# A change to a kernel

A Trainium2 kernel in raw Bass. Each change is traced through the code before it is run; then its result is given, and at the end why.

## The inputs

From the reference program:

~~~python
kernel_name = 'mk_rec_standalone_d1_rec_r8_a6f00c'
_drawn_inputs = setup_inputs
def setup_inputs(seed: int=0):
    np.random.seed(seed)
    _w = jnp.asarray
    def _rec_inputs():
        import jax
        import jax.numpy as jnp
        _rk = jax.random.key(seed)
        r_sequence_ids = jax.random.randint(jax.random.fold_in(_rk, 1), (1024, 200), 35, 109962, jnp.int32)
        return r_sequence_ids
    r_sequence_ids = _rec_inputs()
    def _L0_rec_setup():
        import jax, jax.numpy as jnp
        import numpy as np
        N_ITEMS = 12500
        HIDDEN = 512
        BATCH = 64
        SEQ = 200
        key = jax.random.key(seed)
        k1, k2, k3 = jax.random.split(key, 3)
        sequence_ids = jax.random.randint(k1, (BATCH, SEQ), 0, 13750, dtype=jnp.int64 if jax.config.jax_enable_x64 else jnp.int32)
        emb_table = jax.random.normal(k2, (N_ITEMS, HIDDEN), dtype=jnp.float32) * 0.02
        proj_w = jax.random.normal(k3, (HIDDEN, N_ITEMS), dtype=jnp.float32) * 0.02
        proj_b = jnp.zeros((N_ITEMS,), dtype=jnp.float32)
        return {'sequence_ids': sequence_ids, 'emb_table': emb_table, 'proj_w': proj_w, 'proj_b': proj_b}
    _L0_rec_all = _L0_rec_setup()
    _L0_rec_in = {k: v for k, v in _L0_rec_all.items() if k in ('emb_table', 'proj_w', 'proj_b')}
    del _L0_rec_all
    return {'r_sequence_ids': r_sequence_ids, 'L0_rec_emb_table': _L0_rec_in['emb_table'], 'L0_rec_proj_w': _L0_rec_in['proj_w'], 'L0_rec_proj_b': _L0_rec_in['proj_b']}
def setup_inputs(seed=0):
    import zlib
    import numpy as np
    out = dict(_drawn_inputs(seed))
    spreads = {'L0_rec_proj_b': (0.0, 0.1)}
    factors = {'L0_rec_emb_table': 2.918, 'L0_rec_proj_w': 2.914}
    for name, (base, spread) in spreads.items():
        noise = np.random.default_rng([zlib.crc32(name.encode()), seed]).standard_normal(out[name].shape)
        drawn = base * np.exp(spread * noise) if base else spread * noise
        out[name] = jnp.asarray(drawn.astype(out[name].dtype))
    for name, factor in factors.items():
        out[name] = (out[name] * factor).astype(out[name].dtype)
    return out
~~~

## The kernel

This version passes the check below. Lines that stand in the diff are not repeated here, as marked.

~~~python
import concourse.bass as bass
# ... lines 2 to 8 stand in the diff
    P = 128
    USERS, SEQ = ids.shape
    ITEMS, HID = table.shape
    TILES = USERS // P
    K = HID // P
# ... lines 14 to 20 stand in the diff
    REST = SORTED - FAST
    REST_AT = 18
# ... lines 23 to 29 stand in the diff
    MORE = -(-(SEQ - FAST) // TOP)
    KEY_OPS = 4
    SORT_OPS = KEY_OPS + 2 * ROUNDS
# ... lines 33 to 41 stand in the diff
    for q in range(LOADS):
        for t in range(1, TILES):
            if JOIN[t] == q:
                steps += [(x, t, 1) for x in range(start[t], q)]
        here = [t for t in range(TILES) if JOIN[t] <= q < start[t] + NB]
        steps.append((q, here[0], len(here)))
    units = [(q, first + m) for q, first, n in steps for m in range(n)]
    UNITS = len(units)
    assert UNITS == TILES * NB
    first_unit = [min(r for r, (x, _) in enumerate(units) if x == q) for q in range(LOADS)]
    last_unit = [max(r for r, (x, _) in enumerate(units) if x == q) for q in range(LOADS)]
    joined = [min(r for r, (_, x) in enumerate(units) if x == t) for t in range(TILES)]
    stores, at = [], 0
    for q, first, n in steps:
# ... lines 56 to 64 stand in the diff
    out_view = out.rearrange("(m p) n -> p m n", p=P)
    ids_view = ids.rearrange("(m p) s -> p m s", p=P)
    bias_view = bias.rearrange("(b n) -> b n", n=BW)
    ctx = ExitStack()
    with ctx:
        def sb(name, shape, dt):
            return ctx.enter_context(nc.sbuf_tensor(name, shape, dt))
        def sem(name):
            return ctx.enter_context(nc.semaphore(name))
        ids_sb = sb("ids_sb", [P, TILES, SEQ], I32)
        shift = sb("shift", [P, SEQ], F32)
        key = sb("key", [P, SEQ], F32)
        top = sb("top", [P, TILES, SORTED], F32)
        index = sb("index", [P, TILES, SORTED], U32)
        count = sb("count", [P, TILES], F32)
# ... lines 80 to 86 stand in the diff
        rounds_f = sb("rounds_f", [1, 2 * TILES], F32)
        need = sb("need", [1, 2 * TILES], I32)
        many = sb("many", [P, 2 * TILES], BF16)
        fits = sb("fits", [P, TILES], F32)
        misses = sb("misses", [P, TILES], F32)
        rest = sb("rest", [P, TILES], BF16)
        before = sb("before", [P, TILES], F32)
# ... lines 94 to 104 stand in the diff
        value = sb("value", [P, 1], F32)
        rest_index = sb("rest_index", [P, TILES], U32)
        rest_rows = sb("rest_rows", [P, HID], F32)
        rest_mean = sb("rest_mean", [P, HID], F32)
        rows = sb("rows", [P, ROWS, HID], F32)
        mean = sb("mean", [P, HID], F32)
        ident = sb("ident", [P, P], F32)
        mean_hi = sb("mean_hi", [P, TILES, K * P], F32R)
        mean_lo = sb("mean_lo", [P, TILES, K * P], F32R)
        fb_key = sb("fb_key", [P, SEQ + AGAIN], F32)
        fb_top = sb("fb_top", [P, TOP], F32)
        fb_index = sb("fb_index", [P, TOP], U32)
        fb_rows = sb("fb_rows", [P, BACK, HID], F32)
        w_raw = sb("w_raw", [P, RAW, K, BW], F32)
        w_hi = sb("w_hi", [P, SPLIT, K, BW], F32R)
# ... lines 120 to 126 stand in the diff
        overs = sums[0:1]
        s_ids0 = sem("first_ids_loaded")
        s_ids = sem("ids_loaded")
        s_const = sem("constants_set")
        s_ident = sem("identity_built")
        s_sort = sem("sort_steps")
        s_index = sem("index_ready")
        s_totals = sem("totals_summed")
        s_before = sem("places_summed")
        s_select = sem("select_steps")
        s_listed = sem("rests_listed")
        s_placed = sem("places_ready")
        s_slot = sem("slot_steps")
        s_rest_index = sem("rest_index_ready")
        s_rest_zeroed = sem("rest_rows_zeroed")
        s_rest_rows = sem("rest_rows_gathered")
        s_rest = sem("rests_summed")
        s_rest_mean = sem("rest_means_ready")
# ... lines 145 to 151 stand in the diff
        s_cleared = sem("sums_cleared")
        s_mean = sem("means_ready")
        s_turned = sem("means_turned")
        s_mean_hi = sem("mean_hi_ready")
        s_mean_lo = sem("mean_lo_ready")
        s_fb = [sem(f"branch_steps{t}") for t in range(TILES)]
        s_fb_go = sem("branch_index_ready")
        s_fb_rows = sem("branch_rows_gathered")
        s_pool_passed = sem("pool_passed")
        s_dve_passed = sem("dve_passed")
        s_raw = [sem(f"w_loaded{i}") for i in range(RAW)]
        s_bias = [sem(f"bias_loaded{i}") for i in range(BIAS)]
# ... lines 164 to 199 stand in the diff
                        store(g)
# ... lines 201 to 209 stand in the diff
        def _(pool):
            def alone():
                pool.sem_inc(s_pool_passed, 1)
            pool.memset(ident[:], 0.0).then_inc(s_ident, 1)
            pool.wait_ge(s_ident, 1)
# ... lines 215 to 221 stand in the diff
            pool.affine_select(out=earlier[:], in_=ones_b[:], compare_op=ALU.is_ge, fill=0.0, base=-1,
                               pattern=[[1, P]], channel_multiplier=-1).then_inc(s_ident, 1)
            def gather(dst, column):
                return pool.indirect_dma_start(
                    out=dst, out_offset=None, in_=table,
                    in_offset=bass.IndirectOffsetOnAxis(ap=column, axis=0),
                    bounds_check=ITEMS - 1, oob_is_err=False)
            for t in range(TILES):
                for j in range(FAST):
# ... lines 231 to 250 stand in the diff
                            alone()
                            for c in range(BACK):
                                gather(fb_rows[:, c], fb_index[:, BACK * turn + c:BACK * turn + c + 1]).then_inc(
                                    s_fb_rows, 16)
# ... lines 255 to 269 stand in the diff
                act.wait_ge(s_raw[q % RAW], 16 * (q // RAW + 1))
                nc.scalar.activation(w_hi[:, q % SPLIT], w_raw[:, q % RAW], ACT.Copy).then_inc(s_w_hi, 1)
# ... lines 272 to 281 stand in the diff
            def rest_share(t):
                if t < ON_PE:
                    act.wait_ge(s_added, FAST * (t + 1))
                else:
                    act.wait_ge(s_rest, t + 1)
# ... lines 287 to 326 stand in the diff
                dve.sem_inc(s_dve_passed, 1)
            def keys(dst, t, step, at):
                dve.tensor_scalar(shift[:], ids_sb[:, t], 0.0, float(ITEMS), ALU.is_lt, ALU.mult).then_inc(step, 1)
                dve.wait_ge(step, at + 1)
                dve.tensor_tensor(dst, shift[:], ids_sb[:, t], ALU.add).then_inc(step, 1)
                dve.wait_ge(step, at + 2)
                dve.tensor_scalar(dst, dst, 0.0, -1.0, ALU.max, ALU.mult).then_inc(step, 1)
                dve.wait_ge(step, at + 3)
                dve.tensor_scalar(dst, dst, float(ITEMS), 0.0, ALU.add, ALU.max).then_inc(step, 1)
                dve.wait_ge(step, at + 4)
            def sort(t, r):
                at = SORT_OPS * t
                if r == 0:
                    keys(key[:], t, s_sort, at)
                eight = top[:, t, TOP * r:TOP * (r + 1)]
                dve.max(eight, key[:]).then_inc(s_sort, 1)
                dve.wait_ge(s_sort, at + KEY_OPS + 2 * r + 1)
                dve.tensor_scalar(index[:, t, TOP * r:TOP * (r + 1)], eight, -1.0, float(ITEMS),
                                  ALU.mult, ALU.add).then_inc(s_index, 1)
# ... lines 346 to 353 stand in the diff
                        dve.max(fb_top[:], fb_key[:, 0:SEQ]).then_inc(s_fb[t], 1)
                        dve.wait_ge(s_fb[t], at + 2 * r + 1)
                        dve.match_replace(fb_key[:, 0:SEQ], fb_top[:], fb_key[:, 0:SEQ], -1.0).then_inc(s_fb[t], 1)
                        dve.wait_ge(s_fb[t], at + 2 * r + 2)
                    at += 2 * (LISTED // TOP) + 1
                    dve.tensor_copy(fb_key[:, SEQ:], fb_top[:, TOP - AGAIN:]).then_inc(s_fb[t], 1)
                    dve.wait_ge(s_fb[t], at)
                    per_round = 2 * TURNS + 2
                    with dve.Fori(0, rounds) as r:
                        step = per_round * r + at
                        dve.max(fb_top[:], fb_key[:]).then_inc(s_fb[t], 1)
                        dve.wait_ge(s_fb[t], step + 1)
                        alone()
                        dve.match_replace(fb_key[:], fb_top[:], fb_key[:], -1.0).then_inc(s_fb[t], 1)
                        dve.tensor_scalar(fb_index[:], fb_top[:], -1.0, float(ITEMS), ALU.mult, ALU.add)
                        for turn in range(TURNS):
                            dve.memset(fb_rows[:], 0.0).then_inc(s_fb_go, 1)
                            done = TURNS * (rounds_before + r) + (turn + 1)
                            dve.wait_ge(s_fb_rows, 16 * BACK * done)
                            for c in range(BACK):
                                dve.tensor_tensor(sums[:], sums[:], fb_rows[:, c], ALU.add).then_inc(s_fb[t], 1)
                                dve.wait_ge(s_fb[t], step + (2 + BACK * turn + c + 1))
                            alone()
            def add_column(c):
                t, j = divmod(c, FAST)
# ... lines 379 to 388 stand in the diff
                dve.tensor_scalar(select[:], slots[:], through[:, t:t + 1], None, ALU.is_lt).then_inc(s_select, 1)
                dve.wait_ge(s_select, 2 * t + 1)
                dve.scalar_tensor_tensor(select[:], slots[:], before[:, t:t + 1], select[:], ALU.is_ge,
                                         ALU.mult).then_inc(s_select, 1)
            def fill_slots(t):
                dve.wait_ge(s_listed, t + 1)
                dve.tensor_scalar(rank[:], turned[:, PLACE:PLACE + 1], -1.0, own_slot[:], ALU.mult, ALU.add).then_inc(s_slot, 1)
                dve.wait_ge(s_slot, 3 * t + 1)
                dve.scalar_tensor_tensor(chosen[:], slots[:, 0:REST], rank[:], turned[:, VALUES:VALUES + REST],
                                         ALU.is_equal, ALU.mult).then_inc(s_slot, 1)
                dve.wait_ge(s_slot, 3 * t + 2)
                dve.tensor_reduce(value[:], chosen[:], AX.X, ALU.add).then_inc(s_slot, 1)
                dve.wait_ge(s_slot, 3 * t + 3)
                dve.tensor_scalar(rest_index[:, t:t + 1], value[:], -1.0, float(ITEMS),
                                  ALU.mult, ALU.add).then_inc(s_rest_index, 1)
            def mean_of(t):
                if t >= ON_PE:
                    dve.wait_ge(s_summed, FAST * (t + 1 - ON_PE))
                else:
                    if t:
                        dve.wait_ge(s_mean, t)
                    dve.memset(sums[:], 0.0).then_inc(s_cleared, 1)
                    dve.wait_ge(s_cleared, t + 1)
                add_further(t)
                if t:
                    dve.wait_ge(s_turned, t)
                dve.wait_ge(s_rest_mean, t + 1)
                dve.scalar_tensor_tensor(mean[:], sums[:], inv_count[:, t:t + 1], rest_mean[:], ALU.mult,
                                         ALU.add).then_inc(s_mean, 1)
            def mean_low(t):
                dve.wait_ge(s_mean_hi, t + 1)
                dve.tensor_tensor(mean_lo[:, t], turned[:], mean_hi[:, t].bitcast(F32), ALU.subtract).then_inc(
                    s_mean_lo, 1)
            def w_low(q):
                dve.wait_ge(s_w_hi, q + 1)
                half = K // 2
                dve.tensor_tensor(w_lo[:, q % SPLIT, 0:half], w_raw[:, q % RAW, 0:half],
                                  w_hi[:, q % SPLIT, 0:half].bitcast(F32), ALU.subtract)
                dve.tensor_tensor(w_lo[:, q % SPLIT, half:], w_raw[:, q % RAW, half:],
                                  w_hi[:, q % SPLIT, half:].bitcast(F32), ALU.subtract).then_inc(s_w_lo, 1)
# ... lines 429 to 443 stand in the diff
            dve.wait_ge(s_ids, 16)
            dve.tensor_scalar(valid, ids_sb[:], float(ITEMS), None, ALU.is_lt).then_inc(s_count, 1)
            dve.wait_ge(s_count, 1)
            dve.tensor_reduce(count[:], valid, AX.X, ALU.add).then_inc(s_count, 1)
            dve.wait_ge(s_count, 2)
            dve.tensor_scalar(many[:, 0:TILES], count[:], -float(FAST), 0.0, ALU.add, ALU.max).then_inc(s_count, 1)
# ... lines 450 to 459 stand in the diff
            dve.wait_ge(s_totals, 1)
            dve.tensor_scalar(misses[:], turned[:, TOTALS + TILES:TOTALS + 2 * TILES], 0.5, None, ALU.is_lt).then_inc(s_count, 1)
            dve.wait_ge(s_count, 8)
            dve.scalar_tensor_tensor(fits[:], turned[:, TOTALS:TOTALS + TILES], P + 0.5, misses[:], ALU.is_lt,
                                     ALU.mult).then_inc(s_count, 1)
            dve.wait_ge(s_count, 9)
            dve.tensor_tensor(rest[:], many[:, 0:TILES], fits[:], ALU.mult).then_inc(s_count, 1)
            dve.tensor_scalar(misses[:], fits[:], -1.0, 1.0, ALU.mult, ALU.add).then_inc(s_count, 1)
            dve.wait_ge(s_overs, 1)
            dve.tensor_scalar(hit[:].rearrange("o t r -> o (t r)"), overs[0:1, 0:TILES * MORE], 1.0, None,
                              ALU.min).then_inc(s_count, 1)
            dve.wait_ge(s_before, 1)
            dve.tensor_copy(before[:], turned[:, BEFORE:BEFORE + TILES]).then_inc(s_count, 1)
            dve.wait_ge(s_count, 13)
            dve.tensor_tensor(through[:], before[:], rest[:], ALU.add).then_inc(s_count, 1)
            dve.wait_ge(s_count, 14)
            choose(0)
# ... lines 477 to 483 stand in the diff
                dve.tensor_reduce(rounds_f[:, t:t + 1], hit[:, 0:t].rearrange("o t r -> o (t r)"), AX.X, ALU.add)
            dve.tensor_reduce(rounds_f[:, TILES:], hit[:], AX.X, ALU.add).then_inc(s_count, 1)
            dve.wait_ge(s_count, 16)
            dve.tensor_copy(need[:], rounds_f[:]).then_inc(s_need, 1)
            dve.wait_ge(s_need, 1)
            w_low(1)
            for r in range(ROUNDS):
                sort(1, r)
            w_low(2)
            choose(1)
            for r in range(ROUNDS):
                sort(2, r)
# ... lines 496 to 509 stand in the diff
                        w_low(q)
                for c in range(FAST * ON_PE, COLS):
# ... lines 512 to 525 stand in the diff
                pe.wait_ge(s_mean, t + 1)
                if t:
                    pe.wait_ge(s_mean_lo, t)
                for k in range(K):
                    last = nc.tensor.transpose(turned[:, k * P:(k + 1) * P], mean[:, k * P:(k + 1) * P], ident[:])
                last.then_inc(s_turned, 1)
            def list_rest(t):
                pe.wait_ge(s_select, 2 * t + 2)
                if t:
                    pe.wait_ge(s_mean_lo, t)
                nc.tensor.transpose(turned[:, 0:P], select[:], ident[:])
                nc.tensor.matmul(turned[:, VALUES:VALUES + REST], select[:], top[:, t, FAST:SORTED], start=True, stop=True)
                nc.tensor.matmul(turned[:, PLACE:PLACE + 1], select[:], before[:, t:t + 1],
                                 start=True, stop=True).then_inc(s_listed, 1)
            def sum_rest(t, start, stop):
                pe.wait_ge(s_placed, t + 1)
                pe.wait_ge(s_rest_rows, 16 * (t + 1))
                nc.tensor.matmul(turned[:], placed[:, t % PLACED], rest_rows[:], start=start, stop=stop).then_inc(s_rest, 1)
            def sum_column(c):
                t, j = divmod(c, FAST)
                if j == 0:
                    pe.wait_ge(s_placed, t + 1)
# ... lines 548 to 559 stand in the diff
            pe.wait_ge(s_count, 14)
            list_rest(0)
# ... lines 562 to 589 stand in the diff
_INS = ["r_sequence_ids", "L0_rec_emb_table", "L0_rec_proj_w", "L0_rec_proj_b"]
def kernel(**inputs):
    import numpy as _np
    import concourse.bacc as _bacc
    from concourse import mybir as _mybir
    from concourse.bass_utils import run_bass_kernel_spmd as _run
    nc = _bacc.Bacc("TRN2", target_bir_lowering=False, num_devices=1)
    arrays, args = {}, []
    for name in _INS:
        a = _np.ascontiguousarray(inputs[name])
        arrays[f"in_{name}_dram"] = a
        args.append(nc.dram_tensor(f"in_{name}_dram", a.shape, _mybir.dt.from_np(a.dtype), kind="ExternalInput").ap())
    shape = (arrays["in_r_sequence_ids_dram"].shape[0], arrays["in_L0_rec_proj_w_dram"].shape[1])
    args.append(nc.dram_tensor("out_0_dram", shape, _mybir.dt.float32, kind="ExternalOutput").ap())
    mean_embedding_projection(nc, *args)
    r = _run(nc, [arrays], core_ids=[0])
    return r.results[0]["out_0_dram"]
~~~

## The check

Each version is built for the chip and then run in the instruction-level simulator with its race detector on. The run must end, and the outputs must be finite and agree with the reference within bounds. A version can fail by a data race, a semaphore race, a deadlock, NaN or inf, wrong values, a read of memory that it has not written, or a refusal by the build. The simulator fills memory that was never written with NaN and refuses most reads of bytes that still belong to an earlier tile. The race detector takes semaphore waits and drains, with what follows from them, as order. Queue order serves between TensorE's matmuls and transposes, except in the row-tile case below; on another engine it does not order a compute instruction's write after an earlier compute instruction's read, whatever the distance. It also counts as data races, when nothing orders them, two engines on one PSUM bank and 32-partition quadrant, reads included; two matmuls from different row tiles of one tiling mode into one bank and quadrant; and two Pool instructions in which different Q7 cores both read or both write the same 16 partitions, the cores being counted from each operand's start partition. A wait on an engine's compute instruction covers its earlier compute instructions. Most reads of SBUF or PSUM bytes last written under another tensor's name are refused, padding included.

## Change 1, to the kernel above

~~~diff
--- before.py
+++ after.py
@@ -2,7 +2,7 @@
 from concourse import mybir
 from contextlib import ExitStack
 def mean_embedding_projection(nc, ids, table, proj, bias, out, FAST=26,
-                              JOIN=(0, 8, 12, 15, 18, 20, 22, 24)):
+                              JOIN=(0, 10, 14, 17, 20, 22, 24, 26)):
     F32, F32R, BF16 = mybir.dt.float32, mybir.dt.float32r, mybir.dt.bfloat16
     I32, U32 = mybir.dt.int32, mybir.dt.uint32
     ALU, ACT, AX = mybir.AluOpType, mybir.ActivationFunctionType, mybir.AxisListType
@@ -14,7 +14,7 @@
     TOP = 8
     BW = 500
     NB = ITEMS // BW
-    BACK = 2
+    BACK = 1
     TURNS = TOP // BACK
     ROUNDS = 5
     SORTED = ROUNDS * TOP
@@ -23,7 +23,10 @@
     LISTED = -(-FAST // TOP) * TOP
     RAW, SPLIT, BIAS, ROWS, PLACED, BANKS = 2, 5, 4, 12, 2, 6
     CH = 2
-    ON_PE = 2
+    ON_PE, DIAGS = 1, 4
+    EARLY_TILES = 4
+    PART_AT = (0, 32, 64)
+    BIAS_ROWS = PART_AT[-1] + NB
     COLS = FAST * TILES
     GROUP, STAGE = 2, 6
     AGAIN = LISTED - FAST
@@ -33,9 +36,11 @@
     SORT_FIRST, SORT_AHEAD = 4, 2
     SORT_NEXT, SELECT_NEXT = (3, 7, 11, 15, 19), 23
     TURN_AHEAD, MEAN_AHEAD, REST_AHEAD, SUM_AHEAD = 1, 3, 3, 3
+    RAW_AT, PARTS_AT = 2, 3
     VALUES, PLACE, TOTALS, BEFORE = P, P + REST, 2 * P, 2 * P + 2 * TILES
     assert NB * BW == ITEMS and FAST % CH == 0 and ROWS % CH == 0 and STAGE * GROUP * BW >= TILES * SEQ
-    assert len(SORT_NEXT) == ROUNDS and PLACE < TOTALS and SORT_FIRST == ON_PE + SORT_AHEAD
+    assert len(SORT_NEXT) == ROUNDS and PLACE < TOTALS
+    assert NB <= PART_AT[1] and BIAS_ROWS <= P
     start = [max(0, q - (SPLIT - 1)) if t else 0 for t, q in enumerate(JOIN)]
     LOADS = start[-1] + NB
     steps = []
@@ -56,9 +61,13 @@
         for m in range(0, n, GROUP):
             stores.append((at + m, q, first + m, min(GROUP, n - m)))
         at += n
+    EARLY = joined[EARLY_TILES]
+    assert all(not r < EARLY < r + n for r, _, _, n in stores)
+    late = sorted({q for q, _ in units[EARLY:]})
+    late_last = [max(r for r, (x, _) in enumerate(units) if x == q) for q in late]
     def column_due(c):
         t, j = divmod(c, FAST)
-        begin, end = (joined[t - 1] - MEAN_AHEAD + 1, joined[t] - SUM_AHEAD) if t >= ON_PE else (2, joined[t] - 2)
+        begin, end = joined[t - 1] - MEAN_AHEAD + 1 if t > 1 else 0, joined[t] - SUM_AHEAD
         return begin + (end - begin) * j // (FAST - 1)
     split_due = [None] * SPLIT + [min(last_unit[q - SPLIT] + 1, first_unit[q] - 1) for q in range(SPLIT, LOADS)]
     w_view = proj.rearrange("(k p) n -> p k n", p=P)
@@ -80,7 +89,6 @@
         count1 = sb("count1", [P, TILES], F32)
         inv_count = sb("inv_count", [P, TILES], F32)
         limit = sb("limit", [P, MORE], I32)
-        over = sb("over", [P, TILES, MORE], F32)
         ones = sb("ones", [P, 1], F32)
         zero = sb("zero", [P, 1], F32)
         hit = sb("hit", [1, TILES, MORE], F32)
@@ -94,11 +102,13 @@
         through = sb("through", [P, TILES], F32)
         ones_b = sb("ones_b", [P, P], BF16)
         earlier = sb("earlier", [P, P], BF16)
-        slot_row = sb("slot_row", [P, P], I32)
         slot_col = sb("slot_col", [P, 1], I32)
         slots = sb("slots", [P, P], F32)
         own_slot = sb("own_slot", [P, 1], F32)
         select = sb("select", [P, P], F32)
+        mask = sb("mask", [P, TILES, FAST], F32)
+        diag = sb("diag", [P, DIAGS, P], F32)
+        pick = sb("pick", [BIAS_ROWS, NB], BF16)
         placed = sb("placed", [P, PLACED, P], F32)
         rank = sb("rank", [P, 1], F32)
         chosen = sb("chosen", [P, REST], F32)
@@ -120,7 +130,12 @@
         w_lo = sb("w_lo", [P, SPLIT, K, BW], F32R)
         bias_sb = sb("bias_sb", [P, BIAS, BW], F32)
         stage = sb("stage", [P, STAGE, GROUP, BW], F32)
-        valid = stage[:].rearrange("p g m n -> p (g m n)")[:, 0:TILES * SEQ].rearrange("p (t s) -> p t s", t=TILES)
+        slot_row = diag[:, 0].bitcast(I32)
+        start_area = stage[:].rearrange("p g m n -> p (g m n)")
+        valid = start_area[:, 0:TILES * SEQ].rearrange("p (t s) -> p t s", t=TILES)
+        over = start_area[:, TILES * SEQ:TILES * (SEQ + MORE)].rearrange("p (t r) -> p t r", t=TILES)
+        bias_raw = bias_sb[0:BIAS_ROWS, RAW_AT]
+        bias_parts = bias_sb[0:BIAS_ROWS, PARTS_AT].bitcast(BF16)[:, 0:BW]
         acc = ctx.enter_context(nc.psum_tensor("acc", [P, BANKS, 512], F32))
         turned = ctx.enter_context(nc.psum_tensor("turned", [P, K * P], F32))
         sums = ctx.enter_context(nc.psum_tensor("sums", [P, HID], F32))
@@ -145,7 +160,7 @@
         s_count = sem("count_steps")
         s_overs = sem("overs_summed")
         s_need = sem("needs_ready")
-        s_zeroed = sem("groups_zeroed")
+        s_zeroed = sem("rows_zeroed")
         s_rows = [sem(f"rows_gathered{i}") for i in range(ROWS)]
         s_added = sem("columns_added_by_tensor")
         s_summed = sem("columns_summed")
@@ -164,36 +179,59 @@
         s_w_hi = sem("w_hi_ready")
         s_w_lo = sem("w_lo_ready")
         s_product = sem("products_done")
+        s_moved_early = sem("banks_freed_early")
         s_moved = sem("banks_freed")
+        s_masks = sem("masks_ready")
+        s_diag = sem("diagonals_ready")
+        s_bias_zero = sem("bias_rows_zeroed")
+        s_bias_raw = sem("bias_rows_loaded")
+        s_bias_hi = sem("bias_high_ready")
+        s_bias_parts = sem("bias_split_steps")
+        s_pick = sem("pick_steps")
         s_stored = [sem(f"stored{i}") for i in range(STAGE)]
         block = ctx.enter_context(nc.Block())
         def further(engine, t):
-            return (engine.value_load(need[0:1, t + TILES:t + TILES + 1], min_val=0, max_val=MORE),
-                    engine.value_load(need[0:1, t:t + 1], min_val=0, max_val=MORE * TILES))
+            return engine.value_load(need[0:1, t + TILES:t + TILES + 1], min_val=0, max_val=MORE)
+        def further_before(engine, t):
+            return engine.value_load(need[0:1, t:t + 1], min_val=0, max_val=MORE * TILES)
+        def wait_moved(engine, n):
+            if n <= EARLY:
+                engine.wait_ge(s_moved_early, n)
+            else:
+                engine.wait_ge(s_moved, n - EARLY)
+        def wait_used(engine, n):
+            if n <= FAST * ON_PE:
+                engine.wait_ge(s_added, n)
+            else:
+                engine.wait_ge(s_summed, n - FAST * ON_PE)
         @block.sync
         def _(sp):
             def load_w(q):
                 if q >= RAW:
                     sp.wait_ge(s_w_lo, q - RAW + 1)
                 sp.dma_start(w_raw[:, q % RAW], w_view[:, :, bass.ts(q % NB, BW)]).then_inc(s_raw[q % RAW], 16)
-            def load_bias(q):
-                if q >= BIAS:
-                    sp.wait_ge(s_moved, last_unit[q - BIAS] + 1)
-                sp.dma_start(bias_sb[:, q % BIAS],
-                             bias_view[q % NB:q % NB + 1].to_broadcast([P, BW])).then_inc(s_bias[q % BIAS], 16)
+            def load_bias(i):
+                if i == PARTS_AT:
+                    sp.wait_ge(s_product, EARLY)
+                elif i >= BIAS:
+                    sp.wait_ge(s_moved, late_last[i - BIAS] + 1 - EARLY)
+                sp.dma_start(bias_sb[:, i % BIAS], bias_view[late[i] % NB:late[i] % NB + 1].to_broadcast([P, BW])).then_inc(
+                    s_bias[i % BIAS], 16)
             def store(g):
                 r, q, first, n = stores[g]
-                sp.wait_ge(s_moved, r + n)
+                wait_moved(sp, r + n)
                 sp.dma_start(out_view[:, first:first + n, bass.ts(q % NB, BW)],
                              stage[:, g % STAGE, 0:n]).then_inc(s_stored[g % STAGE], 16)
             sp.dma_start(ids_sb[:, 0], ids_view[:, 0]).then_inc(s_ids0, 16)
             sp.dma_start(ids_sb[:, 1:], ids_view[:, 1:]).then_inc(s_ids, 16)
             for q in range(RAW):
                 load_w(q)
-            for q in range(BIAS):
-                load_bias(q)
+            sp.wait_ge(s_bias_zero, 1)
+            for at in PART_AT:
+                sp.dma_start(bias_raw[at:at + NB], bias_view).then_inc(s_bias_raw, 16)
             for q in range(RAW, SPLIT + RAW):
                 load_w(q)
+            sp.wait_ge(s_bias_parts, 3)
             for r in range(UNITS):
                 for g in range(len(stores)):
                     if stores[g][0] + stores[g][3] - 1 == r:
@@ -201,9 +239,9 @@
                 for q in range(SPLIT + RAW, LOADS):
                     if split_due[q - RAW] == r:
                         load_w(q)
-                for q in range(BIAS, LOADS):
-                    if last_unit[q - BIAS] == r:
-                        load_bias(q)
+                for i in range(len(late)):
+                    if r == (joined[EARLY_TILES - 1] if i < PARTS_AT else EARLY if i == PARTS_AT else late_last[i - BIAS]):
+                        load_bias(i)
             for i in range(STAGE):
                 sp.wait_ge(s_stored[i], 16 * len(range(i, len(stores), STAGE)))
         @block.gpsimd
@@ -215,7 +253,7 @@
             pool.affine_select(out=ident[:], in_=ident[:], compare_op=ALU.not_equal, fill=1.0, base=0,
                                pattern=[[-1, P]], channel_multiplier=1).then_inc(s_ident, 1)
             pool.iota(limit[:], pattern=[[TOP, MORE]], base=FAST, channel_multiplier=0).then_inc(s_ident, 1)
-            pool.iota(slot_row[:], pattern=[[1, P]], base=0, channel_multiplier=0).then_inc(s_ident, 1)
+            pool.iota(slot_row, pattern=[[1, P]], base=0, channel_multiplier=0).then_inc(s_ident, 1)
             pool.iota(slot_col[:], pattern=[[1, 1]], base=0, channel_multiplier=1).then_inc(s_ident, 1)
             pool.memset(ones_b[:], 1.0).then_inc(s_ident, 1)
             pool.wait_ge(s_ident, 6)
@@ -231,20 +269,27 @@
                     c = FAST * t + j
                     if j == REST_AT:
                         pool.wait_ge(s_rest_index, t + 1)
-                        pool.wait_ge(s_rest_zeroed, t + 1)
+                        if t:
+                            pool.wait_ge(s_rest, t)
+                        else:
+                            pool.wait_ge(s_rest_zeroed, 1)
                         alone()
                         gather(rest_rows[:], rest_index[:, t:t + 1]).then_inc(s_rest_rows, 16)
                     if j % TOP == 0:
                         pool.wait_ge(s_index, ROUNDS * t + j // TOP + 1)
                     if c % CH == 0:
-                        pool.wait_ge(s_zeroed, c // CH + 1)
+                        if c < ROWS:
+                            pool.wait_ge(s_zeroed, c // CH + 1)
+                        else:
+                            wait_used(pool, c - ROWS + CH)
                         alone()
                     elif j % TOP == 0:
                         alone()
                     gather(rows[:, c % ROWS], index[:, t, j:j + 1]).then_inc(s_rows[c % ROWS], 16)
                 pool.wait_ge(s_need, 1)
-                rounds, rounds_before = further(pool, t)
+                rounds = further(pool, t)
                 with pool.If(rounds > 0):
+                    rounds_before = further_before(pool, t)
                     with pool.Fori(0, rounds) as r:
                         for turn in range(TURNS):
                             pool.wait_ge(s_fb_go, TURNS * (rounds_before + r) + (turn + 1))
@@ -255,15 +300,20 @@
         @block.scalar
         def _(act):
             def clear(g):
-                c = CH * g
-                if c >= ROWS:
-                    used = c - ROWS + CH
-                    if used <= FAST * ON_PE:
-                        act.wait_ge(s_added, used)
-                    else:
-                        act.wait_ge(s_summed, used - FAST * ON_PE)
-                nc.scalar.activation(rows[:, c % ROWS:c % ROWS + CH].rearrange("p c d -> p (c d)"),
+                nc.scalar.activation(rows[:, CH * g:CH * (g + 1)].rearrange("p c d -> p (c d)"),
                                      zero[:, 0:1].to_broadcast([P, CH * HID]), ACT.Copy).then_inc(s_zeroed, 1)
+            def diagonal(c):
+                if c >= DIAGS:
+                    act.wait_ge(s_added, c - DIAGS + 1)
+                t, j = divmod(c, FAST)
+                nc.scalar.activation(diag[:, c % DIAGS], ident[:], ACT.Copy, scale=mask[:, t, j:j + 1]).then_inc(s_diag, 1)
+            def move_out(r):
+                g = max(x for x in range(len(stores)) if stores[x][0] <= r)
+                if r == stores[g][0] and g >= STAGE:
+                    act.wait_ge(s_stored[g % STAGE], 16 * (g // STAGE))
+                act.wait_ge(s_product, r + 1)
+                nc.scalar.activation(stage[:, g % STAGE, r - stores[g][0]], acc[:, r % BANKS, 0:BW],
+                                     ACT.Copy).then_inc(s_moved_early, 1)
             def w_high(q):
                 if q >= SPLIT:
                     act.wait_ge(s_product, last_unit[q - SPLIT] + 1)
@@ -272,10 +322,6 @@
             def mean_high(t):
                 act.wait_ge(s_turned, t + 1)
                 nc.scalar.activation(mean_hi[:, t], turned[:], ACT.Copy).then_inc(s_mean_hi, 1)
-            def clear_rest(t):
-                if t:
-                    act.wait_ge(s_rest, t)
-                nc.scalar.activation(rest_rows[:], zero[:, 0:1].to_broadcast([P, HID]), ACT.Copy).then_inc(s_rest_zeroed, 1)
             def place(t):
                 act.wait_ge(s_rest_index, t + 1)
                 nc.scalar.activation(placed[:, t % PLACED], turned[:, 0:P], ACT.Copy).then_inc(s_placed, 1)
@@ -287,40 +333,35 @@
                 nc.scalar.activation(rest_mean[:], turned[:], ACT.Copy,
                                      scale=inv_count[:, t:t + 1]).then_inc(s_rest_mean, 1)
             act.wait_ge(s_const, 1)
-            ring = ROWS // CH
-            for g in range(ring):
+            for g in range(ROWS // CH):
                 clear(g)
-            clear_rest(0)
+            nc.scalar.activation(rest_rows[:], zero[:, 0:1].to_broadcast([P, HID]), ACT.Copy).then_inc(s_rest_zeroed, 1)
             w_high(0)
             w_high(1)
+            act.wait_ge(s_bias_raw, 16 * len(PART_AT))
+            nc.scalar.activation(bias_parts, bias_raw, ACT.Copy).then_inc(s_bias_hi, 1)
+            act.wait_ge(s_masks, 2)
+            for c in range(DIAGS):
+                diagonal(c)
             place(0)
-            for g in range(FAST // CH):
-                clear(g + ring)
-                if g % 2 and 2 + g // 2 < SPLIT:
-                    w_high(2 + g // 2)
+            for c in range(DIAGS, FAST):
+                diagonal(c)
+                if c in (14, 18, 22):
+                    w_high(2 + (c - 14) // 4)
             rest_share(0)
-            clear_rest(1)
             mean_high(0)
             for r in range(UNITS):
-                if r - 1 in joined[:-1]:
-                    place(joined.index(r - 1) + 1)
+                if r in joined[:-1]:
+                    place(joined.index(r) + 1)
                 if r + TURN_AHEAD in joined[1:]:
                     mean_high(joined.index(r + TURN_AHEAD))
+                if r + REST_AHEAD in joined[1:]:
+                    rest_share(joined.index(r + REST_AHEAD))
                 for q in range(SPLIT, LOADS):
-                    if split_due[q] == r + 1:
+                    if split_due[q] == r:
                         w_high(q)
-                if r + REST_AHEAD in joined[1:]:
-                    t = joined.index(r + REST_AHEAD)
-                    if t >= ON_PE:
-                        rest_share(t)
-                        if t + 1 < TILES:
-                            clear_rest(t + 1)
-                if r == joined[1] - 2:
-                    rest_share(1)
-                    clear_rest(2)
-                for g in range(FAST // CH, COLS // CH - ring):
-                    if column_due(CH * g + CH - 1) + (CH * g >= FAST * ON_PE) == r:
-                        clear(g + ring)
+                if r < EARLY:
+                    move_out(r)
         @block.vector
         def _(dve):
             def alone():
@@ -346,8 +387,9 @@
                 dve.match_replace(key[:], eight, key[:], -1.0).then_inc(s_sort, 1)
                 dve.wait_ge(s_sort, at + KEY_OPS + 2 * r + 2)
             def add_further(t):
-                rounds, rounds_before = further(dve, t)
+                rounds = further(dve, t)
                 with dve.If(rounds > 0):
+                    rounds_before = further_before(dve, t)
                     keys(fb_key[:, 0:SEQ], t, s_fb[t], 0)
                     at = KEY_OPS
                     for r in range(LISTED // TOP):
@@ -379,10 +421,11 @@
                 dve.wait_ge(s_rows[c % ROWS], 16 * (c // ROWS + 1))
                 if j == 0:
                     dve.wait_ge(s_mean, t)
-                    dve.tensor_copy(sums[:], rows[:, c % ROWS]).then_inc(s_summed, 1)
+                    dve.tensor_scalar(sums[:], rows[:, c % ROWS], mask[:, t, j:j + 1], None, ALU.mult).then_inc(s_summed, 1)
                 else:
                     dve.wait_ge(s_summed, c - FAST * ON_PE)
-                    dve.tensor_tensor(sums[:], sums[:], rows[:, c % ROWS], ALU.add).then_inc(s_summed, 1)
+                    dve.scalar_tensor_tensor(sums[:], rows[:, c % ROWS], mask[:, t, j:j + 1], sums[:], ALU.mult,
+                                             ALU.add).then_inc(s_summed, 1)
             def choose(t):
                 if t:
                     dve.wait_ge(s_listed, t)
@@ -429,15 +472,17 @@
             def move_out(r):
                 q, _ = units[r]
                 g = max(x for x in range(len(stores)) if stores[x][0] <= r)
-                if r == first_unit[q]:
-                    dve.wait_ge(s_bias[q % BIAS], 16 * (q // BIAS + 1))
+                i = late.index(q)
+                if r == max(EARLY, first_unit[q]):
+                    dve.wait_ge(s_bias[i % BIAS], 16 * (i // BIAS + 1))
                 if r == stores[g][0] and g >= STAGE:
                     dve.wait_ge(s_stored[g % STAGE], 16 * (g // STAGE))
                 dve.wait_ge(s_product, r + 1)
                 dve.tensor_tensor(stage[:, g % STAGE, r - stores[g][0]], acc[:, r % BANKS, 0:BW],
-                                  bias_sb[:, q % BIAS], ALU.add).then_inc(s_moved, 1)
+                                  bias_sb[:, i % BIAS], ALU.add).then_inc(s_moved, 1)
             dve.memset(zero[:], 0.0).then_inc(s_const, 1)
             dve.memset(ones[:], 1.0).then_inc(s_const, 1)
+            dve.memset(bias_raw, 0.0).then_inc(s_bias_zero, 1)
             dve.wait_ge(s_ids0, 16)
             for r in range(ROUNDS):
                 sort(0, r)
@@ -450,10 +495,14 @@
             dve.tensor_scalar(many[:, TILES:], count[:], float(SORTED), None, ALU.is_gt).then_inc(s_count, 1)
             dve.tensor_scalar(count1[:], count[:], 1.0, None, ALU.max).then_inc(s_count, 1)
             dve.wait_ge(s_ident, 7)
-            dve.tensor_tensor(over[:], count[:].rearrange("p (t o) -> p t o", o=1).to_broadcast([P, TILES, MORE]),
+            dve.tensor_tensor(over, count[:].rearrange("p (t o) -> p t o", o=1).to_broadcast([P, TILES, MORE]),
                               limit[:].rearrange("p (o r) -> p o r", o=1).to_broadcast([P, TILES, MORE]),
                               ALU.is_gt).then_inc(s_count, 1)
-            dve.tensor_copy(slots[:], slot_row[:])
+            dve.tensor_copy(slots[:], slot_row).then_inc(s_masks, 1)
+            dve.wait_ge(s_masks, 1)
+            dve.tensor_tensor(mask[:], count[:].rearrange("p (t o) -> p t o", o=1).to_broadcast([P, TILES, FAST]),
+                              slots[:, 0:FAST].rearrange("p (o j) -> p o j", o=1).to_broadcast([P, TILES, FAST]),
+                              ALU.is_gt).then_inc(s_masks, 1)
             dve.tensor_copy(own_slot[:], slot_col[:])
             dve.wait_ge(s_count, 5)
             dve.reciprocal(inv_count[:], count1[:]).then_inc(s_count, 1)
@@ -477,7 +526,19 @@
             dve.tensor_tensor(hit[:], hit[:], misses[0:1].rearrange("o (t r) -> o t r", r=1).to_broadcast([1, TILES, MORE]),
                               ALU.mult).then_inc(s_count, 1)
             fill_slots(0)
+            low, lowest = (slice(at, at + NB) for at in PART_AT[1:])
+            dve.tensor_tensor(pick[:], ident[0:BIAS_ROWS, 0:NB], ident[0:BIAS_ROWS, low], ALU.add).then_inc(s_pick, 1)
+            dve.wait_ge(s_pick, 1)
+            dve.tensor_tensor(pick[:], pick[:], ident[0:BIAS_ROWS, lowest], ALU.add).then_inc(s_pick, 1)
             w_low(0)
+            dve.wait_ge(s_bias_hi, 1)
+            dve.tensor_tensor(bias_parts[low], bias_raw[low], bias_parts[low], ALU.subtract)
+            dve.tensor_tensor(bias_raw[lowest], bias_raw[lowest], bias_parts[lowest], ALU.subtract).then_inc(s_bias_parts, 1)
+            dve.wait_ge(s_bias_parts, 1)
+            dve.tensor_copy(bias_parts[lowest], bias_raw[lowest]).then_inc(s_bias_parts, 1)
+            dve.wait_ge(s_bias_parts, 2)
+            dve.tensor_tensor(bias_parts[lowest], bias_raw[lowest], bias_parts[lowest], ALU.subtract).then_inc(
+                s_bias_parts, 1)
             dve.wait_ge(s_count, 15)
             dve.memset(rounds_f[:, 0:1], 0.0)
             for t in range(1, TILES):
@@ -496,14 +557,14 @@
             w_low(3)
             for r in range(ROUNDS):
                 sort(3, r)
-            w_low(4)
             mean_of(0)
             mean_low(0)
+            fill_slots(1)
+            w_low(4)
             for r in range(UNITS):
-                move_out(r)
-                if r + TURN_AHEAD + 1 in joined[1:]:
-                    mean_low(joined.index(r + TURN_AHEAD + 1))
-                if r in joined[:-1]:
+                if r >= EARLY:
+                    move_out(r)
+                if r and r in joined[:-1]:
                     fill_slots(joined.index(r) + 1)
                 for q in range(SPLIT, LOADS):
                     if split_due[q] == r:
@@ -512,14 +573,14 @@
                     if column_due(c) == r:
                         add_column(c)
                         t, j = divmod(c, FAST)
-                        if t + SORT_AHEAD < TILES and j in SORT_NEXT:
+                        if SORT_FIRST <= t + SORT_AHEAD < TILES and j in SORT_NEXT:
                             sort(t + SORT_AHEAD, SORT_NEXT.index(j))
                         if t + 1 < TILES and j == SELECT_NEXT:
                             choose(t + 1)
-                if r == joined[0] + 1:
-                    choose(2)
                 if r + MEAN_AHEAD in joined[1:]:
                     mean_of(joined.index(r + MEAN_AHEAD))
+                if r + TURN_AHEAD + 1 in joined[1:]:
+                    mean_low(joined.index(r + TURN_AHEAD + 1))
         @block.tensor
         def _(pe):
             def turn(t):
@@ -548,12 +609,13 @@
                 if j == FAST - 1:
                     sum_rest(t, False, False)
                 pe.wait_ge(s_rows[c % ROWS], 16 * (c // ROWS + 1))
-                nc.tensor.matmul(turned[:], ident[:], rows[:, c % ROWS], start=j == 0, stop=j == FAST - 1).then_inc(s_added, 1)
+                pe.wait_ge(s_diag, c + 1)
+                nc.tensor.matmul(turned[:], diag[:, c % DIAGS], rows[:, c % ROWS], start=j == 0, stop=j == FAST - 1).then_inc(s_added, 1)
             pe.wait_ge(s_count, 6)
             pe.wait_ge(s_const, 2)
             pe.wait_ge(s_ident, 7)
             nc.tensor.matmul(turned[:, TOTALS:TOTALS + 2 * TILES], ones_b[:], many[:], start=True, stop=True).then_inc(s_totals, 1)
-            nc.tensor.matmul(overs[0:1, 0:TILES * MORE], ones[:], over[:].rearrange("p t r -> p (t r)"),
+            nc.tensor.matmul(overs[0:1, 0:TILES * MORE], ones[:], start_area[:, TILES * SEQ:TILES * (SEQ + MORE)],
                              start=True, stop=True).then_inc(s_overs, 1)
             pe.wait_ge(s_count, 10)
             nc.tensor.matmul(turned[:, BEFORE:BEFORE + TILES], earlier[:], rest[:], start=True, stop=True).then_inc(s_before, 1)
@@ -562,28 +624,30 @@
             for c in range(FAST):
                 sum_column(c)
             turn(0)
+            pe.wait_ge(s_bias_parts, 3)
+            pe.wait_ge(s_pick, 2)
             for r in range(UNITS):
                 q, t = units[r]
-                if r - 1 in joined[:-1]:
-                    list_rest(joined.index(r - 1) + 1)
-                for c in range(FAST, FAST * ON_PE):
-                    if column_due(c) == r:
-                        sum_column(c)
                 if r + REST_AHEAD in joined[ON_PE:]:
                     sum_rest(joined.index(r + REST_AHEAD), True, True)
                 if r + TURN_AHEAD in joined[1:]:
                     turn(joined.index(r + TURN_AHEAD))
                 if r == joined[t]:
                     pe.wait_ge(s_mean_lo, t + 1)
+                    if t + 1 < TILES:
+                        list_rest(t + 1)
                 if r == first_unit[q]:
                     pe.wait_ge(s_w_lo, q + 1)
                 if r >= BANKS:
-                    pe.wait_ge(s_moved, r - BANKS + 1)
+                    wait_moved(pe, r - BANKS + 1)
                 bank = acc[:, r % BANKS, 0:BW]
+                if r < EARLY:
+                    nc.tensor.matmul(bank, pick[:, q % NB:q % NB + 1].to_broadcast([BIAS_ROWS, P]), bias_parts,
+                                     start=True, stop=False)
                 for k in range(K):
                     hi, lo = (x[:, t, k * P:(k + 1) * P] for x in (mean_hi, mean_lo))
                     high, low = (x[:, q % SPLIT, k] for x in (w_hi, w_lo))
-                    nc.tensor.matmul(bank, hi, high, start=k == 0, stop=False)
+                    nc.tensor.matmul(bank, hi, high, start=k == 0 and r >= EARLY, stop=False)
                     nc.tensor.matmul(bank, hi, low, start=False, stop=False)
                     last = nc.tensor.matmul(bank, lo, high, start=False, stop=k == K - 1)
                 last.then_inc(s_product, 1)
~~~

### Trace

1. The hunks in order, without judgement.
- JOIN becomes (0,10,14,17,20,22,24,26). BACK goes 2→1. ON_PE goes 2→1, with DIAGS=4 and EARLY_TILES=4. PART_AT and BIAS_ROWS=64+25=89 are new.
- `EARLY`, `late` and `late_last` are new, and `column_due` is rewritten.
- `slot_row` becomes a view of `diag` slot 0. `over` becomes a view of `stage`. `bias_raw` and `bias_parts` are views of `bias_sb` slots 2 and 3. `mask`, `diag` and `pick` are new tensors.
- SP: the bias rows are loaded into slot 2, `load_bias` now runs over `late`, and stores use `wait_moved`.
- Pool: gathers wait on use of the slot instead of re-zeroing, and `rounds_before` moves inside the If.
- ACT: `diagonal` is added, `move_out` handles r<EARLY, and the clears after the first ring are gone.
- DVE: masked adds, the bias split, `pick`, and `move_out` for r>=EARLY only.
- PE: `diag` is the stationary operand in `sum_column`, and a bias matmul opens each bank for r<EARLY.

2. The unit order by hand. `start` = 0,6,10,13,16,18,20,22 and LOADS=47.
- q 0–9 with tile 0: units 0–9.
- Tile 1 catches up x=6..9: units 10–13. q 10–13 with two tiles: 14–21.
- Tile 2 catches up 10..13: units 22–25. q 14–16 with three tiles: 26–34.
- Tile 3 catches up 13..16: units 35–38. q=17: 39–42, q=18: 43–46, q=19: 47–50.
- Tile 4 catches up x=16,17,18,19: units 51–54, then q=20 from 55.

So `joined[4]`=51=EARLY and `late`=[16..46]. The store assertion holds, since unit 51 begins its own step of size one.

3. Can stale gathered rows spoil a mean? The first 12 row slots are zeroed by `clear`. Later padding leaves an older finite row in the slot. `mask` is count > j, built from `slots` after `s_masks` 1, so such a row is multiplied by 0. Unused slots of `rest_rows` meet zero rows of `placed`. Slot reuse is closed by `wait_used(pool, c - ROWS + CH)` and `pool.wait_ge(s_rest, t)`.

4. The views. `slot_row` is read by DVE in `tensor_copy(slots[:], slot_row).then_inc(s_masks, 1)`, and ACT writes `diag` only after `act.wait_ge(s_masks, 2)`. `over` takes stage elements from 1600, 8·MORE=176 of them, within 6000. ACT's first stage write follows `s_product` 1, which comes after the PE read of `over`. The views keep their tensor's name.

5. The bias split. DVE memsets 89 rows, then SP loads 25 rows at partitions 0, 32 and 64. All three share `s_bias_raw`, but the only wait is for the full 48. ACT writes high parts for all rows, including the zero gaps. DVE then makes the middle part at 32 and the remainder at 64, with waits on `s_bias_parts` 1 and 2 between dependent steps. Two-input operations start in one quadrant each. `pick` has ones at b, 32+b and 64+b. PE waits for `s_bias_parts` 3 and `s_pick` 2. The first matmul has `start=True`, and the k=0 one has `start` False for r<51, so the sum is right.

6. Reuse of slots 2 and 3. SP passes `s_bias_parts` 3 before the loop, so `load_bias(2)` overwrites `bias_raw` after its readers. `load_bias(3)` waits `s_product` 51, so the last PE read of `bias_parts` is over. SP issues loads 0, 1 and 2 at r=`joined[3]`=35 and load 3 at r=51.

7. Does DVE wait for those loads? Each load increments `s_bias[i % BIAS]`. The only consumer wait is under `if r == max(EARLY, first_unit[q])`.
- r=51: q=16, first_unit 32, max 51. The wait `s_bias[0]` >= 16 is executed.
- r=52: q=17, first_unit 39, max 51. 52≠51, so no wait on `s_bias[1]`.
- r=53: q=18, first_unit 43, max 51. No wait on `s_bias[2]`.
- r=54: q=19, first_unit 47, max 51. No wait on `s_bias[3]`.
- r=55: q=20, first_unit 55. The wait `s_bias[0]` >= 32 is executed.

Units 52–54 each read `bias_sb[:, i % BIAS]` for i=1,2,3 without the completion of the DMA that wrote it.

8. Might some other wait imply it? DVE at r=52 waits `s_product` 53, and possibly `s_stored` for its stage slot. PE waits on moved banks, weights and means, never on `s_bias`. A store's semaphore covers that store only: the Trainium skill's DMA page states that two DMAs, even on one queue, are not ordered in completion and that only the full semaphore count says the data landed. SP itself waits on no `s_bias`. The wait at r=51 is for slot 0 alone. `s_bias[1]` is first waited on at q=21 (i=5), after the read at r=52. Nothing closes the suspicion: write by DMA and read by DVE are unordered. For i=3 the load is issued only around unit 51, so it is even near in time.

9. The fallback branch. `per_round = 2 * TURNS + 2` is unchanged. With BACK=1, TURNS=8, it gives 18, but a round increments `s_fb[t]` 2+8·1=10 times. In round r=1 the wait asks for at+19 while only at+11 can be reached. This hangs if a tile needs two rounds. A tile enters the branch if some count exceeds 40 or its rest total exceeds 128. With a valid share near 0.113 of 200 ids, counts average about 23, and over 1024 users one above 40 is roughly a one-in-eight chance. It depends on the data.

10. Remaining order. ACT's `w_high(q)` at `split_due[q] == r` needs products up to `last_unit[q-SPLIT]`+1 <= r, which PE can reach before `move_out(r)`. Stage slots at the handover: DVE's units wait `s_stored`, and `wait_moved` splits the counts at 51 correctly. `list_rest(1)` at r=0 follows `s_mean_lo` 1 and needs `s_select` 4, already given by `choose(1)`. The removed `over`, `slot_row` and half of `fb_rows` outweigh `mask`, `diag` and `pick` in space.

11. Weighing. The missing `s_bias` waits at units 52, 53 and 54 are met on every schedule and every input. The hang in the branch is only possible on some inputs. The forecast is a data race on `bias_sb` slots 1 to 3 between the bias DMAs and the DVE `move_out`.

Verdict before the run: it fails with a data race (chance of passing: 4 in 100).

### Result

The version failed with a data race.

~~~text
RaceCondition: Single-core race (core 0)
READ(bias_sb) without proper synchronization with prior op WRITE(bias_sb) that updates bias_loaded3 to 16, but this READ only waited on bias_loaded3 >= 0. The prior op is SDMA packets on HWDGE queue of SP (qSPDynamicHW) engines 0,1,2,3,4,5,6,7,8,9,10,11,12,13,14,15 (#70 on engine 0).
Prior Instruction I-185 :  SP DMACopy wait:S[products_done]>=51 out=[dt.float32@bias_sb_set+1500:[[2000, 128], [1, 500]]] in=[dt.float32@in_L0_rec_proj_b_dram_set+9500:[[0, 128], [1, 500]]] queue=qSPDynamicHW mode=Copy oob_is_err=True cce_op=AluOpType.bypass single_packet=False ant_dge_precooked=True  update:S[bias_loaded3]+=16
Current Instruction I-4108 : DVE TensorTensor wait:S[products_done]>=55 out=[dt.float32@stage_set+5000:[[6000, 128], [1, 500]]] in=[dt.float32@acc_set:[[3072, 128], [1, 500]], dt.float32@bias_sb_set+1500:[[2000, 128], [1, 500]]] op=AluOpType.add  update:S[banks_freed]++1
~~~

## Trying a fix

Step 7 holds: unit 54's `move_out` (I-4108, `products_done` >= 55) reads slot 3 written by I-185, without `bias_loaded3` >= 16. The wait belongs at each block's first unit from `EARLY` on. Step 9's `per_round` slip needs `BACK` for the literal 2.

~~~diff
--- before.py
+++ after.py
@@ -401,5 +401,5 @@
                     dve.tensor_copy(fb_key[:, SEQ:], fb_top[:, TOP - AGAIN:]).then_inc(s_fb[t], 1)
                     dve.wait_ge(s_fb[t], at)
-                    per_round = 2 * TURNS + 2
+                    per_round = BACK * TURNS + 2
                     with dve.Fori(0, rounds) as r:
                         step = per_round * r + at
@@ -474,5 +474,5 @@
                 g = max(x for x in range(len(stores)) if stores[x][0] <= r)
                 i = late.index(q)
-                if r == max(EARLY, first_unit[q]):
+                if r == min(x for x in range(EARLY, UNITS) if units[x][0] == q):
                     dve.wait_ge(s_bias[i % BIAS], 16 * (i // BIAS + 1))
                 if r == stores[g][0] and g >= STAGE:
~~~

Units 51 to 54 now wait on their own slots. Loads 1 and 2 are issued before load 3, which needs 51 products and, through the store ahead of it on SP, unit 51 moved, so no cycle forms. Load 5 waits until unit 52 is moved, so counts stay unambiguous. `per_round` becomes 10, matching two steps and eight adds. The remaining risk is a fault in units 55 onward, which the stopped run hid; the hand-traced joins at 65, 81 and 99 repeat the earlier pattern. Chance of passing: 85 in 100.

The patched version passed the check.

The run confirms that the wait cures the race, though the patched version was not run on a chip. Units 52 to 54 gain their waits, and nothing of the change is given up; those of 52 and 53 repeat order that they already had. It does not prove the `per_round` hunk, which was not tested alone and may have met no second round. The forecast's "65, 81 and 99" is off: tile 0 has left by q=25, so tile 7 joins at 98, and the printed trace stops at unit 55.

## Why change 1 failed

The rule that decides the case comes from the Trainium skill's DMA page: only the full count of 16 says that all of a DMA's data has landed. Before the change DVE moved out every unit, so its wait at `first_unit[q]` preceded all reads of that column's bias. A chip has the same hazard: DVE could add stale bytes, among them the old `bias_parts`; not run.

The trace in hindsight. The forecast of a data race was right, and step 7 found the missing wait.

Step 8 is false: "A store's semaphore covers that store only". The Trainium skill's DMA page says that the increment lands after every earlier write from that SDMA engine, across its queues. Bias loads 1 and 2 go out in iteration 35 and `load_w(20)` in iteration 36. DVE's `w_low(20)` at unit 38 depends on the full count of that load through `s_w_hi`, so slots 1 and 2 had landed.

Step 11 is therefore false where it says that the missing waits "at units 52, 53 and 54 are met on every schedule". Only unit 54 races. Step 7's list of missing waits holds, but its closing sentence, that units 52 to 54 each read "without the completion of the DMA that wrote it", is true of unit 54 alone.

Step 9's count stands: 18 against 10 increments, at+19 against at+11. The patched version corrects it, but its pass does not test that if no tile took a second round.

To carry over. When a consumer takes over part-way through a unit order, recompute its first use of each loaded buffer over its own units and list by hand which units execute the load wait. Before calling each unwaited read a race, check whether, as here, a later awaited DMA on the same queue and the same engines already covers it.
